# A change to a kernel

A Trainium2 kernel in Tile for eight cores. Each change is traced through the code before it is run; then its result is given, and at the end why.

## The inputs

From the reference program:

~~~python
kernel_name = 'mk_recurrent_d1_jaxref_r8_2ecb94'
~~~

The reference program's inputs, by name, type and shape, before any split over the cores:

~~~text
L0_attn_hidden_states: bfloat16 [8, 512, 256]
L0_attn_q_a_w: bfloat16 [192, 256]
L0_attn_q_a_ln_w: bfloat16 [192]
L0_attn_q_b_w: bfloat16 [3072, 192]
L0_attn_kv_a_w: bfloat16 [128, 256]
L0_attn_kv_a_ln_w: bfloat16 [64]
L0_attn_kv_b_w: bfloat16 [4096, 64]
L0_attn_o_w: bfloat16 [256, 2048]
L0_ffn_w1: bfloat16 [8, 256, 1024]
L0_ffn_b1: bfloat16 [8, 1024]
L0_ffn_w2: bfloat16 [8, 1024, 256]
L0_ffn_b2: bfloat16 [8, 256]
~~~

## The kernel

This version passes the check below. Parts that the changes do not touch are left out, as marked.

~~~python
import ml_dtypes
import numpy as np
import concourse.bass as bass
from concourse import mybir
G8 = [list(range(8))]
CORES = ("core_a", "core_b", "hbm")
BF = mybir.dt.bfloat16
FH = mybir.dt.float16
F32 = mybir.dt.float32
ACT = mybir.ActivationFunctionType
ALU = mybir.AluOpType
AX = mybir.AxisListType
BIG = 1.0e30
# ... lines 14 to 16 left out
        "L0_attn_q_b_w": (CORES, None),
        "L0_attn_kv_b_w": (CORES, None),
        "L0_attn_o_w": (None, CORES),
        "L0_ffn_w1": (CORES, None, None),
        "L0_ffn_b1": (CORES, None),
        "L0_ffn_w2": (CORES, None, None),
        "L0_ffn_b2": (CORES, None),
    }
def _tables():
    inv = 1.0 / 10000.0 ** (np.arange(0, 64, 2, dtype=np.float64) / 64)
    ang = np.outer(inv, np.arange(512))
# ... lines 28 to 34 stand in the diff
    def __init__(self, caps):
        self.caps, self.ops, self.users, self.pools = caps, [], {}, {k: [] for k in caps}
        self.free = dict.fromkeys(("PE", "V", "A", "P", "SP", "X", "D"), 0.0)
        self.table = None
    def buf(self, tag):
        b = (tag, len(self.users))
        self.users[b] = []
        return b
    def held(self, tag, until):
        b = self.buf(tag)
        self.pools[tag].append(b)
        self.users[b].append(dict(done=until, eng=None, lat=0.0))
        return b
    def op(self, key, engs, fn, deps=(), new=(), use=(), lat=0.0, table=None):
        o = dict(key=key, engs=engs, fn=fn, deps=[d for d in deps if d], new=list(new), lat=lat, table=table, done=None, eng=None)
        for b in list(new) + list(use):
            self.users[b].append(o)
        self.ops.append(o)
        return o
    def _after(self, o, eng):
        if o["eng"] is None:
            return o["done"]
        same = o["eng"] == eng and o["eng"] in ("PE", "SP")
        return o["done"] + o["lat"] + (0.0 if same else self.HOP.get(o["eng"], self.LAT))
    def run(self):
        left = list(self.ops)
        order = []
        while left:
            best = None
            for o in left:
# ... lines 65 to 67 left out
                for b in o["new"]:
# ... lines 69 to 74 left out
                for e, d in o["engs"].items():
# ... lines 76 to 80 left out
                t, e, d, _ = pick
# ... lines 82 to 84 left out
            _, o, e, t, d = best
# ... lines 86 to 92 left out
            order.append((o, e))
        self.span = max(o["done"] for o in self.ops)
        return order
def kernel(tc, ins, outs):
    nc = tc.nc
    with (
        tc.sbuf_pool(name="sb", bufs=1) as sb,
        tc.sbuf_pool(name="wk", bufs=2) as wk,
        tc.psum_pool(name="pg", bufs=2) as pg,
        tc.psum_pool(name="pst", bufs=3) as pst,
        tc.psum_pool(name="po", bufs=2) as po,
        tc.manual_schedule(),
    ):
        _body(tc, nc, ins, outs[0], sb, wk, pg, pst, po)
def _body(tc, nc, ins, out, sb, wk, pg, pst, po):
# ... lines 108 to 111 left out
    w1, b1, w2, b2 = ins["L0_ffn_w1"], ins["L0_ffn_b1"], ins["L0_ffn_w2"], ins["L0_ffn_b2"]
    V, S, T, P = nc.vector, nc.scalar, nc.tensor, nc.gpsimd
    const = nc.inline_tensor(_tables(), name="consts")
    g_send = nc.dram_tensor("g_send", [8, 64 * 256], BF)
    g_recv = nc.dram_tensor("g_recv", [8, 64 * 256], BF)
    xs = sb.tile([128, 4, 256], BF, name="xs")
    qb_n = sb.tile([128, 2, 192], BF, name="qb_n")
    qb_r = sb.tile([128, 192], BF, name="qb_r")
    kvb = sb.tile([128, 4, 64], BF, name="kvb")
    owt = sb.tile([128, 2, 256], BF, name="owt")
    qa = sb.tile([96, 2, 256], BF, name="qa")
    kva = sb.tile([128, 256], BF, name="kva")
    qlnb = sb.tile([96, 2], BF, name="qlnb")
    vec = sb.tile([16, 128], BF, name="vec")
    b2z = sb.tile([128, 256], BF, name="b2z")
    w1t = sb.tile([128, 2, 1024], BF, name="w1t")
    w2t = sb.tile([128, 8, 256], BF, name="w2t")
    cs = sb.tile([128, 1024], FH, name="cs")
    cos, sin = cs[:, 0:512], cs[:, 512:1024]
    epsln = sb.tile([128, 1], F32, name="epsln")
    epsrm = sb.tile([128, 1], F32, name="epsrm")
    lnsc = sb.tile([128, 1], F32, name="lnsc")
    zero = sb.tile([128, 1], F32, name="zero")
# ... lines 135 to 141 stand in the diff
    qbv = qbw.rearrange("(h d) q -> h d q", h=2)
    xv = x[0].rearrange("(t p) f -> p t f", p=128)
    P.memset(vec[:], 0.0)
    nc.scalar.dma_start(out=xs[:, 0:2, :], in_=xv[:, 0:2, :])
    nc.sync.dma_start(out=qa[:], in_=qaw.rearrange("(a p) f -> p a f", a=2))
    S.preload_act_table_set("natural_log_exp_and_others")
    nc.sync.dma_start(out=xs[:, 2:4, :], in_=xv[:, 2:4, :])
    nc.sync.dma_start(out=qb_n[:], in_=qbv[:, 0:128, :].rearrange("h d q -> d h q"))
    nc.sync.dma_start(out=kvb[:], in_=kvbw.rearrange("(s d) c -> d s c", d=128))
    nc.sync.dma_start(out=qb_r[0:64, :], in_=qbv[0, 128:192, :])
    with nc.allow_non_contiguous_dma("192 weights, one to a partition"):
# ... lines 153 to 156 left out
    nc.sync.dma_start(out=vec[0:8, :], in_=b1[0].rearrange("(a b) -> a b", a=8))
    nc.sync.dma_start(out=cs[:], in_=const[:, :])
    V.memset(identB[:], 1.0)
# ... lines 160 to 165 left out
    V.memset(mask[:], 0.0)
    P.affine_select(identB[:], identB[:], [[-1, 128]], ALU.is_equal, 0.0, base=0, channel_multiplier=1)
    P.tensor_copy(ident[:], identB[:])
    xr = sb.tile([128, 2, 512], BF, name="xr")
    xn = sb.tile([128, 4, 256], FH, name="xn")
    xT = sb.tile([128, 8, 2, 64], FH, name="xT")
    xF = sb.tile([128, 8, 2, 64], FH, name="xF")
    mv = sb.tile([128, 4, 2], F32, name="mv")
    vb = sb.tile([128, 4], BF, name="vb")
    rs = sb.tile([128, 4], F32, name="rs")
    st = sb.tile([128, 4, 6], F32, name="st")
    qmean = sb.tile([96, 2], F32, name="qmean")
    qc = sb.tile([96, 2, 256], FH, name="qc")
    qlnf = sb.tile([96, 2], F32, name="qlnf")
    vecT = sb.tile([128, 16], F32, name="vecT")
    WG = sb.tile([96, 2, 256], FH, name="WG")
    WGo = sb.tile([128, 256], FH, name="WGo")
    EW = sb.tile([96, 8, 2, 256], FH, name="EW")
    EWx = sb.tile([96, 2, 2, 8, 64], FH, name="EWx")
    EWo = sb.tile([128, 8, 256], FH, name="EWo")
# ... lines 186 to 192 stand in the diff
    rq = sb.tile([128, 512], F32, name="rq")
    rk = sb.tile([128, 512], F32, name="rk")
    tk = sb.tile([128, 2, 512], FH, name="tk")
    owT = sb.tile([128, 2, 256], BF, name="owT")
    hT = sb.tile([128, 8, 512], BF, name="hT")
# ... lines 198 to 205 stand in the diff
    plan.table = "ln"
    plan.free.update(V=1.9, A=2.2, P=1.2, X=0.0)
    COL, COLD = 0.00052, 0.00084
    tiles = {}
    def at(t):
        return dict(done=t, eng=None, lat=0.0)
    def copy(e, dst, src):
        (V.tensor_copy if e == "V" else S.copy)(dst, src)
    a_qa, a_x0, a_x1, a_qbn, a_kvb, a_qln, a_qbr, a_kva, a_vec, a_cs = map(at, (2.25, 2.85, 3.3, 3.8, 4.15, 4.75, 4.9, 5.4, 6.2, 7.2))
    def warm(e):
        pd = pst.tile([128, 512], F32, name="s_d", tag="s")
        for _ in range(6):
            T.matmul(pd[:], lhsT=wz[:, 0:128], rhs=wz[:], start=True, stop=True)
    op(-100, {"PE": 3.3}, warm, new=[buf("s")])
    o1 = op(-90, {"V": 0.8}, lambda e: V.tensor_reduce(qmean[:], qa[:], axis=AX.X, op=ALU.add), deps=[a_qa])
    o1 = o_mean = op(-80, {"V": 0.07}, lambda e: V.tensor_scalar(qmean[:], qmean[:], -1.0 / 256, None, ALU.mult), deps=[o1])
    def centre(e):
        if e == "V":
            V.tensor_tensor(qc[:], qa[:], qmean[:].unsqueeze(2).broadcast_to([96, 2, 256]), ALU.add)
        else:
            for a in range(2):
                S.activation(qc[:, a, :], qa[:, a, :], ACT.Identity, bias=qmean[:, a : a + 1])
    o1 = op(-80, {"V": 0.6, "A": 0.7}, centre, deps=[o1])
    def qtr(e):
        pk = tiles["qT"] = pg.tile([128, 1024], FH, name="g_q", tag="g")
        for c in range(2):
            for a in range(2):
                T.transpose(pk[:, 192 * c + 96 * a : 192 * c + 96 * a + 96], qc[:, a, 128 * c : 128 * c + 128], ident[0:96, 0:96])
    b = buf("g")
    o1 = qtr_ok = op(-80, {"PE": 0.45}, qtr, deps=[o1], new=[b])
    qaT_ok = op(-80, {"V": 0.26, "A": 0.37}, lambda e: copy(e, qaT[:].rearrange("p c f -> p (c f)"), tiles["qT"][:, 0:384]), deps=[o1], use=[b])
    bxr, xr_ok, prev = buf("o"), [], []
    for hf in range(2):
        def xtr(e, hf=hf):
            if hf == 0:
                tiles["xr"] = po.tile([128, 2, 512], BF, name="o_r", tag="o")
            for t in (2 * hf, 2 * hf + 1):
                for c in range(2):
                    T.transpose(tiles["xr"][:, c, 128 * t : 128 * t + 128], xs[:, t, 128 * c : 128 * c + 128], identB[:])
        o1 = op(-82 + hf, {"PE": 0.43}, xtr, deps=[(a_x0, a_x1)[hf]] + prev, new=[] if hf else [bxr], use=[bxr] if hf else [])
        prev = [o1]
        xr_ok.append(op(-82 + hf, {"V": 0.34, "A": 0.48}, lambda e, hf=hf: copy(e, xr[:, :, 256 * hf : 256 * hf + 256], tiles["xr"][:, :, 256 * hf : 256 * hf + 256]), deps=[o1], use=[bxr]))
# ... lines 248 to 252 left out
    vb_ok = op(-74, {"V": 0.07}, lambda e: V.tensor_scalar(vb[:], mv[:, :, 1], 192e-6, 192e-11, ALU.mult, ALU.add), deps=[ag])
    o1 = op(-74, {"A": 0.19}, lambda e: S.activation(rs[:], mv[:, :, 1], ACT.Ln, bias=epsln[:]), deps=[ag], table="ln")
    rs_ok = op(-74, {"A": 0.1}, lambda e: S.activation(rs[:], rs[:], ACT.Exp, scale=-0.5), deps=[o1], table="ln")
    xns = [op(-73, {"V": 0.26}, lambda e, t=t: V.tensor_scalar(xn[:, t, :], xs[:, t, :], mv[:, t, 0:1], rs[:, t : t + 1], ALU.subtract, ALU.mult), deps=[rs_ok]) for t in range(4)]
    bx, xT_ok = buf("o"), []
    prev = []
    for c in range(2):
        def ntr(e, c=c):
            if c == 0:
                tiles["xT"] = po.tile([128, 1024], FH, name="o_x", tag="o")
            for t in range(4):
                T.transpose(tiles["xT"][:, 512 * c + 128 * t : 512 * c + 128 * t + 128], xn[:, t, 128 * c : 128 * c + 128], ident[:])
        o1 = op(KEY["xn"], {"PE": 0.25}, ntr, deps=xns + prev, new=[] if c else [bx], use=[bx] if c else [])
        prev = [o1]
        xT_ok.append(op(KEY["xn"], {"V": 0.33}, lambda e, c=c: copy(e, xT[:, :, c, :], tiles["xT"][:, 512 * c : 512 * c + 512].rearrange("p (s f) -> p s f", s=8)), deps=[o1], use=[bx]))
    ql = op(-95, {"V": 0.07}, lambda e: V.tensor_copy(qlnf[:], qlnb[:]), deps=[a_qln])
    def wg1(e):
        pw = tiles["pw"] = pst.tile([128, 2, 128], F32, name="s_w", tag="s")
        for a in range(2):
            for h in range(2):
                T.matmul(pw[0:96, a, 64 * h : 64 * h + 64], lhsT=qb_n[:, h, 96 * a : 96 * a + 96], rhs=kvb[:, 2 * h, :], start=True, stop=True)
    def wg2(e):
        pr = tiles["pr"] = pg.tile([128, 2, 128], BF, name="gb", tag="g")
        for a in range(2):
            T.transpose(pr[0:96, a, :], qb_r[:, 96 * a : 96 * a + 96], identB[:])
    def scaled(e, dst, src, a):
        if e == "V":
            V.tensor_scalar(dst, src, qlnf[:, a : a + 1], None, ALU.mult)
        else:
            S.activation(dst, src, ACT.Copy, scale=qlnf[:, a : a + 1])
# ... lines 283 to 285 left out
    w1_ = op(-95, {"PE": 0.3}, wg1, deps=[a_qbn, a_kvb], new=[bw])
    w2_ = op(-95, {"PE": 0.25}, wg2, deps=[a_qbr], new=[br])
    wgs = []
    for a in range(2):
        wgs.append(op(-95, {"V": 0.2, "A": 0.25}, lambda e, a=a: scaled(e, WG[:, a, 0:128], tiles["pw"][0:96, a, :], a), deps=[w1_, ql], use=[bw]))
        wgs.append(op(-95, {"V": 0.2, "A": 0.25}, lambda e, a=a: scaled(e, WG[:, a, 128:256].rearrange("p (a h j) -> p h a j", a=2, h=2), split(tiles["pr"][0:96, a, :]), a), deps=[w2_, ql], use=[br]))
    def spread(e):
        with tc.collective(replica_groups=G8, shared_outs=[EW[:], xF[:]], sems=2) as cc:
            r0, r1 = cc.sems
            n0 = cc.remote_dma_broadcast_einops(EW[:].rearrange("p r a f -> p r (a f)"), WG[:].rearrange("p a f -> p (a f)"), remote_sem=r0, repeat=gather)
            n1 = cc.remote_dma_broadcast_einops(xF[:].rearrange("p s c f -> p s (c f)"), xT[:].rearrange("p s c f -> p s (c f)"), remote_sem=r1, rearrange="R p S f -> S p R f")
            cc.wait_inc(r0, n0, acquire=[EW[:]])
            cc.wait_inc(r1, n1, acquire=[xF[:]])
    sent = op(-71, {"X": 0.01}, lambda e: None, deps=wgs, lat=3.2)
    shared = op(-71, {"P": 0.3}, spread, deps=wgs + xT_ok + [at(4.7)])
# ... lines 301 to 307 stand in the diff
        P.memset(row0[0:1, :], 1.0)
        P.memset(CV[:, :, 64:66], 1.0)
    late_ok = op(-70, {"P": 1.2}, late)
    ewx = []
    for a in range(2):
        ewx.append(op(-81, {"V": 0.34}, lambda e, a=a: V.tensor_copy(EWx[:, a].rearrange("p k r f -> p r k f"), EW[:, :, a, 128:256].rearrange("p r (k f) -> p r k f", k=2)), deps=[sent, shared]))
    pqq = [buf("s"), buf("s")]
    def warmq(e):
        tiles["psq"] = po.tile([128, 512], F32, name="o_q", tag="o")
        for _ in range(4):
            T.matmul(tiles["psq"][:], lhsT=wz[:, 0:128], rhs=wz[:], start=True, stop=True)
    prev = []
    for hf in range(2):
        def qmm(e, hf=hf):
            if hf == 0:
                tiles["qq"] = [pst.tile([128, 512], F32, name="s_q", tag="s") for a in range(2)]
            for a in range(2):
                for c in range(2):
                    T.matmul(tiles["qq"][a][0:96, 256 * hf : 256 * hf + 256], lhsT=qaT[:, c, 96 * a : 96 * a + 96], rhs=xr[:, c, 256 * hf : 256 * hf + 256], start=c == 0, stop=c == 1)
        prev = [op(-81 + hf, {"PE": 0.45}, qmm, deps=[qaT_ok, xr_ok[hf]] + prev, new=[] if hf else pqq, use=pqq if hf else [])]
    def square(e, a):
        if e == "V":
            V.tensor_tensor(sqq[:, a, :], tiles["qq"][a][0:96, :], tiles["qq"][a][0:96, :], ALU.mult)
        else:
            S.activation(sqq[:, a, :], tiles["qq"][a][0:96, :], ACT.Square)
    sq = [op(-80, {"A": 0.48}, lambda e, a=a: square(e, a), deps=prev, use=[pqq[a]]) for a in range(2)]
    dm = op(-71, {"A": 0.1}, lambda e: nc.scalar.dma_start(out=w1t[:], in_=w1[0].rearrange("(c p) f -> p c f", p=128)), deps=sq + [at(6.8)], lat=3.6)
    w1_ok = dm
    owt_ok = op(-70, {"A": 0.1}, lambda e: nc.scalar.dma_start(out=owt[:], in_=ow.rearrange("(c p) d -> p c d", p=128)), deps=[dm], lat=1.0)
    dm = op(-69, {"A": 0.1}, lambda e: nc.scalar.dma_start(out=w2t[:], in_=w2[0].rearrange("(c p) f -> p c f", p=128)), deps=[owt_ok], lat=4.5)
    w2_ok = op(-68, {"SP": 0.4}, lambda e: nc.sync.dma_start(out=b2z[0:1, :], in_=b2[0:1, :]), deps=[dm, b2_z], lat=4.0)
    def sumsq(e, a):
        T.matmul(tiles["psq"][:], lhsT=o192[:], rhs=sqq[:, a, :], start=a == 0, stop=a == 1)
    def addvar(e):
        for t in range(4):
            T.matmul(tiles["psq"][:, 128 * t : 128 * t + 128], lhsT=vb[:, t : t + 1].broadcast_to([128, 128]), rhs=identB[:], start=False, stop=False)
    bsq = buf("o")
    o1 = op(-80, {"PE": 0.86}, warmq, deps=prev, new=[bsq])
    o1 = op(-80, {"PE": 0.25}, lambda e: sumsq(e, 0), deps=[sq[0], o1], use=[bsq])
    o1 = op(-80, {"PE": 0.22}, addvar, deps=[vb_ok, o1], use=[bsq])
    o1 = op(-80, {"PE": 0.25}, lambda e: sumsq(e, 1), deps=[sq[1], o1], use=[bsq])
    o1 = op(-80, {"A": 0.57}, lambda e: S.activation(rq[:], tiles["psq"][:], ACT.Ln, bias=zero[:], scale=1.0 / 192), deps=[o1], use=[bsq], table="ln")
    o1 = op(-80, {"A": 0.61}, lambda e: S.activation(rq[:], rq[:], ACT.Exp, scale=-0.5, bias=lnsc[:]), deps=[o1], table="ln")
    cq_ok = [op(-80, {"V": 0.6}, lambda e, a=a: V.tensor_tensor(cq[:, a, :], tiles["qq"][a][0:96, :], rq[0:96, :], ALU.mult), deps=[o1], use=[pqq[a]]) for a in range(2)]
    def kvtr(e):
        pk = tiles["kv"] = pst.tile([128, 1024], BF, name="y_t", tag="y", bufs=1)
        for c in range(2):
            T.transpose(pk[:, 128 * c : 128 * c + 128], kva[:, 128 * c : 128 * c + 128], identB[:])
    def kvev(e):
        pkv = tiles["kv"][:, 0:256].rearrange("p (c f) -> p c f", c=2)
        V.tensor_copy(kvT[:, :, 0:64], pkv[:, :, 0:64])
        V.tensor_scalar(kvT[:, :, 64:128], pkv[:, :, 64:128], -1.0, None, ALU.mult)
        V.tensor_copy(kvT[:, :, 128:192], pkv[:, :, 0:64])
        V.tensor_copy(kvT[:, :, 192:224], pkv[:, :, 96:128])
        V.tensor_scalar(kvT[:, :, 224:256], pkv[:, :, 64:96], -1.0, None, ALU.mult)
    b = buf("y")
    o1 = op(KEY["kv"], {"PE": 0.22}, kvtr, deps=[a_kva], new=[b])
    kv_ok = op(KEY["kv"], {"V": 0.62}, kvev, deps=[o1], use=[b])
    bk0, bk1 = buf("s"), buf("y")
    def kmm(e, i):
        tiles["kk", i] = pst.tile([128, 512], F32, name="s_k", tag="s") if i == 0 else pst.tile([128, 512], F32, name="y_k", tag="y", bufs=1)
        for c in range(2):
            T.matmul(tiles["kk", i][:], lhsT=kvT[:, c, 128 * i : 128 * i + 128], rhs=xT[:, :, c, :], start=c == 0, stop=c == 1)
    km = [op(KEY["kv"], {"PE": 0.45}, lambda e, i=i: kmm(e, i), deps=[kv_ok] + xT_ok, new=[(bk0, bk1)[i]]) for i in range(2)]
    def ksquare(e):
        if e == "V":
            V.tensor_tensor(sqk[:], tiles["kk", 0][:], tiles["kk", 0][:], ALU.mult)
        else:
            S.activation(sqk[:], tiles["kk", 0][:], ACT.Square)
    o1 = op(KEY["kv"], {"A": 0.48}, ksquare, deps=[km[0]], use=[bk0])
    def ksum(e):
        T.matmul(tiles["pss"][:], lhsT=o64[:], rhs=sqk[:], start=True, stop=True)
    def warmk(e):
        tiles["pss"] = po.tile([128, 512], F32, name="o_k", tag="o")
        for _ in range(3):
            T.matmul(tiles["pss"][:], lhsT=wz[:, 0:128], rhs=wz[:], start=True, stop=True)
    b = buf("o")
    o2 = op(KEY["kv"], {"PE": 0.7}, warmk, deps=km, new=[b])
    o1 = op(KEY["kv"], {"PE": 0.26}, ksum, deps=[o1, o2, late_ok], use=[b])
    o1 = op(KEY["kv"], {"A": 0.57}, lambda e: S.activation(rk[0:64, :], tiles["pss"][0:64, :], ACT.Ln, bias=epsrm[0:64]), deps=[o1], use=[b], table="ln")
    rk_ok = op(KEY["kv"], {"A": 0.53}, lambda e: S.activation(rk[0:64, :], rk[0:64, :], ACT.Exp, scale=-0.5), deps=[o1], table="ln")
    def vecs(e):
        pv = tiles["pv"] = pg.tile([128, 512], F32, name="g_v", tag="g")
        T.matmul(pv[:, 0:9], lhsT=vec[0:9, :], rhs=identB[0:9, 0:9], start=True, stop=True)
    b = buf("g")
    o1 = op(-62, {"PE": 0.15}, vecs, deps=[a_vec], new=[b])
    vec_ok = op(-62, {"V": 0.07}, lambda e: V.tensor_copy(vecT[:, 0:9], tiles["pv"][:, 0:9]), deps=[o1], use=[b])
    vec_ok = op(-62, {"V": 0.07}, lambda e: V.tensor_scalar(vecT[0:64, 8:9], vecT[0:64, 8:9], -1.0, None, ALU.mult), deps=[vec_ok])
    cs_ok = a_cs
    k1 = op(KEY["keys"], {"V": 0.6}, lambda e: V.tensor_tensor(tk[64:128, 0, :], tiles["kk", 0][64:128, :], cos[64:128, :], ALU.mult), deps=[km[0], cs_ok], use=[bk0])
    k2 = op(KEY["keys"], {"V": 0.6}, lambda e: V.tensor_tensor(tk[64:128, 1, :], tiles["kk", 1][64:128, :], sin[64:128, :], ALU.mult), deps=[km[1], cs_ok], use=[bk1])
    k3 = op(KEY["keys"], {"V": 0.66}, lambda e: V.scalar_tensor_tensor(KT[0:64, :], tiles["kk", 0][0:64, :], vecT[0:64, 8:9], rk[0:64, :], ALU.mult, ALU.mult), deps=[rk_ok, vec_ok], use=[bk0])
# ... lines 400 to 416 stand in the diff
        b = buf("g")
        def up(e, f=f):
            ph = tiles["h", f] = pg.tile([128, 512], F32, name="g_h", tag="g")
            for c in range(2):
                T.matmul(ph[:], lhsT=w1t[:, c, 128 * f : 128 * f + 128], rhs=xF[:, :, c, :], start=c == 0, stop=c == 1)
        m = op(KEY["up"] + KEY["up1"] * f, {"PE": 1024 * COL}, up, deps=[xF_ok, w1_ok], new=[b])
        gelus.append(op(KEY["up"] + KEY["up1"] * f, {"A": 0.57}, lambda e, f=f: S.activation(hT[:, f, :], tiles["h", f][:], ACT.Gelu, bias=vecT[:, f : f + 1]), deps=[m, vec_ok, table], use=[b], table="gelu"))
    gelus = [op(KEY["up"] + 50, {"A": 0.0}, lambda e: S.preload_act_table_set("exp_and_others"), deps=gelus, table="exp")]
# ... lines 425 to 432 stand in the diff
            b = buf("s")
            def mm(e, G=G, k=k):
                pab = tiles["r", G, k] = pst.tile([128, 512], F32, name="s_r", tag="s")
                project(pab[:], lambda a: EWx[:, a, k, 2 * G : 2 * G + 2, :].rearrange("p r f -> p (r f)"))
            def ev(e, G=G, k=k):
                if k == 0:
                    tiles["ab", G] = wk.tile([128, 2, 512], FH, name="ab")
                copy(e, tiles["ab", G][:, k, :], tiles["r", G, k][:])
            m = op(KEY["rope"] + 4 * G, {"PE": 1024 * COL}, mm, deps=cq_ok + ewx, new=[b])
            evs.append(op(KEY["rope"] + 4 * G, {"A": 0.48, "V": 0.6}, ev, deps=[m] + evs, new=[bab] if k == 0 else [], use=[b] + ([bab] if k else [])))
        def m1(e, G=G):
            tt = tiles["tt", G] = wk.tile([128, 4, 512], FH, name="tt")
            V.tensor_tensor(tt[:, 0:2, :], tiles["ab", G][:], cos.unsqueeze(1).broadcast_to([128, 2, 512]), ALU.mult)
        def m2(e, G=G):
# ... lines 447 to 456 stand in the diff
        o4 = op(KEY["rope"] + 4 * G, {"P": 1.1, "V": 0.34}, add, deps=[o1, o2], use=[btt])
# ... lines 458 to 488 stand in the diff
            for c in range(2):
                T.transpose(pt[:, 256 * h + 128 * c : 256 * h + 128 * c + 128], owt[:, c, 128 * h : 128 * h + 128], identB[:])
    def ow3(e):
        pwo = tiles["wo"] = pg.tile([128, 512], F32, name="gwo", tag="g")
        for h in range(2):
            T.matmul(pwo[64 * h : 64 * h + 64, 0:256], lhsT=kvb[:, 2 * h + 1, :], rhs=owT[:, h, :], start=True, stop=True)
    def ow5(e):
        with tc.collective(replica_groups=G8, shared_outs=[EWo[:]], sems=1) as cc:
            (r,) = cc.sems
            n = cc.remote_dma_broadcast_einops(EWo[:], WGo[:], remote_sem=r, repeat=gather)
            cc.wait_inc(r, n, acquire=[EWo[:]])
    b1_, b2_ = buf("g"), buf("g")
    w_ = op(KEY["ow"], {"PE": 0.3}, ow1, deps=[owt_ok], new=[b1_])
    w_ = op(KEY["ow"], {"V": 0.34, "A": 0.48}, lambda e: copy(e, owT[:].rearrange("p a b -> p (a b)"), tiles["ow"][:, 0:512]), deps=[w_], use=[b1_])
    w_ = op(KEY["ow"], {"PE": 0.3}, ow3, deps=[w_], new=[b2_])
    w_ = op(KEY["ow"], {"V": 0.34}, lambda e: V.tensor_scalar(WGo[:], tiles["wo"][:, 0:256], 0.5, None, ALU.mult), deps=[w_], use=[b2_])
    wo_done = op(KEY["ow"], {"P": 2.4}, ow5, deps=[w_] + nope_dmas, lat=1.0)
# ... lines 506 to 509 left out
    for tt_ in range(4):
        for part in range(3):
            def down(e, tt_=tt_, part=part):
                if not yf:
                    yf[0] = pst.tile([128, 512], F32, name="y_all", tag="y", bufs=1)
                pfi = yf[0][:, 256:512]
                if part == 0:
                    T.matmul(pfi, lhsT=row0[:], rhs=b2z[:], start=True, stop=False)
                for f in ((0, 1), (2, 3, 4), (5, 6, 7))[part]:
                    T.matmul(pfi, lhsT=hT[:, f, 128 * tt_ : 128 * tt_ + 128], rhs=w2t[:, f, :], start=False, stop=f == 7)
            prev = op(KEY["down"] + KEY["down1"] * (3 * tt_ + part), {"PE": 768 * COL}, down, deps=[prev, w2_ok, late_ok] + gelus + (gates[-2:] if part == 0 else []), new=[by] if first else [])
            first = False
        t1 = op(KEY["down"] + KEY["down1"] * 3 * tt_, {"A": 0.27}, lambda e, tt_=tt_: S.activation(yt[:, tt_, :], yf[0][:, 256:512], ACT.Tanh, scale=0.5), deps=[prev], table="exp")
        t2 = op(KEY["down"] + KEY["down1"] * 3 * tt_, {"V": 0.34}, lambda e, tt_=tt_: V.scalar_tensor_tensor(g2[:, tt_, :], yt[:, tt_, :], 1.0, yf[0][:, 256:512], ALU.add, ALU.mult), deps=[t1])
        gates += [t1, t2]
    def send_gate(e):
        with tc.collective(replica_groups=G8, shared_outs=[g_recv[:, :]], sems=1) as cc:
            (r,) = cc.sems
            n = cc.remote_dma_broadcast_einops(
                g_recv[:, :].rearrange("s c -> (s c)"), g_send[:, :].rearrange("s c -> (s c)"),
                remote_sem=r, rearrange="R (S c) -> S (R c)")
            cc.wait_inc(r, n, acquire=[g_recv[:, :]])
# ... lines 532 to 612 stand in the diff
        def norm(e, t=t, g=g):
            O = tiles["O", t, g] = wk.tile([128, 4, 64], FH, name="O", bufs=3)
            V.tensor_tensor(O[:], tiles["o", t, g][:, :, 0:64], tiles["rc", t, g][:].unsqueeze(2).broadcast_to([128, 4, 64]), ALU.mult)
        def otr(e, t=t, g=g):
            spare = t == TILES[-1] and g > 1
            pOT = tiles["ot", t, g] = (pst if spare else po).tile([128, 8, 128], FH, name="o7", tag="s" if spare else "o")
            for r in range(2):
# ... lines 620 to 632 stand in the diff
        r_ = op(n + KEY["ot"], {"PE": 256 * COL}, otr, deps=[r_], new=[bo], use=[gr["O"]])
        r_ = op(n + KEY["ot"], {"V": 0.2, "A": 0.27}, otev, deps=[r_], new=[bot], use=[bo])
        if g == 0:
            pos = TILES.index(t)
            ydeps = [] if pos == 3 else [outs_[TILES[pos - 1]], yprev] if pos else gates
            ylast = [buf("s")] if pos == 3 else []
        yprev = op(n + KEY["proj"], {"PE": 512 * COL}, proj, deps=[r_, wo_done] + (ydeps if g == 0 else [yprev]), new=ylast if g == 0 else [], use=[bot] + (ylast if g else []))
        if g < 3:
            continue
        def out1(e, t=t):
            ys = tiles["ys", t] = sb.tile([128, 256], F32, name="ys%d" % t)
            half = 256 * (TILES.index(t) % 2)
            V.tensor_tensor(ys[:], tiles["y", t][:, half : half + 256], gg[:, t, :], ALU.mult)
        def out2(e, t=t):
            yo = tiles["yo", t] = sb.tile([128, 256], BF, name="yo%d" % t)
            (P if e == "P" else V).tensor_tensor(yo[:], tiles["ys", t][:], xs[:, t, :], ALU.add)
        def out3(e, t=t):
            ya = tiles["ya", t] = sb.tile([128, 8, 256], BF, name="ya%d" % t)
            halves = [slice(0, 64), slice(64, 128)] if t == TILES[-1] else [slice(0, 128)]
# ... lines 652 to 655 left out
        def out4(e, t=t):
            if t == TILES[-1]:
# ... lines 658 to 662 left out
        r_ = op(n + KEY["out"], {"V": 0.34} if t == TILES[-1] else {"P": 0.7}, out2, deps=[r_])
        r_ = op(n + KEY["out"], {"P": 0.3}, out3, deps=[r_, last_send], lat=0.4)
        last_send = op(n, {"D": 1.46}, lambda e: None, deps=[r_], lat=0.8)
        r_ = op(n, {"SP": 0.4}, out4, deps=[last_send], lat=0.65)
        plan.end = op(n, {"D": 1.56}, lambda e: None, deps=[r_], lat=1.4)
# ... lines 668 to 670 left out
~~~

## The check

Each version is built for the chip and then run in the instruction-level simulator with its race detector on. The run must end, and the outputs must be finite and agree with the reference within bounds. A version can fail by a data race, a semaphore race, a deadlock, NaN or inf, wrong values, a read of memory that it has not written, or a refusal by the build. The simulator fills memory that was never written with NaN and refuses most reads of bytes that still belong to an earlier tile. Tile gives a tile its slot at its first write; tiles of one tag take their slots in the order in which the code first writes them, while other ready work may be reordered; a deadlock over slots is found when the kernel is built.

## Change 1, to the kernel above

~~~diff
--- before.py
+++ after.py
@@ -28,7 +28,6 @@
     return np.concatenate([np.tile(np.cos(ang), (4, 1)), np.tile(np.sin(ang), (4, 1))], 1).astype(np.float16)
 TILES = (3, 2, 1, 0)
 ADDED = (1, 0)
-HEADS = {3: 2, 2: 2, 1: 4, 0: 4}
 KEY = dict(early=0.377, kv=-71.733, xn=-70.416, keys=-18.374, up=-5.252, up1=-1.033, rope=-20.381, nope=-11.259, ow=-1.636, down=0.812, down1=0.869, score=-2.677, max=-1.452, exp=0.966, tr=-0.169, ev=6.442, pv=-1.971, norm=-3.934, ot=-2.93, proj=5.686, out=1.349, bias=0.063, alpha=0.001)
 class _Plan:
     HOP, LAT = {"PE": 0.2}, 0.13
@@ -135,7 +134,7 @@
     wz = sb.tile([128, 512], BF, name="wz")
     identB = sb.tile([128, 128], BF, name="identB")
     ident = sb.tile([128, 128], FH, name="identH")
-    mask = sb.tile([128, 512], BF, name="mask")
+    mask = sb.tile([128, 960], BF, name="mask")
     row0 = sb.tile([128, 128], BF, name="row0")
     o192 = sb.tile([96, 128], BF, name="o192")
     o64 = sb.tile([128, 128], BF, name="o64")
@@ -186,7 +185,7 @@
     qaT = sb.tile([128, 2, 192], FH, name="qaT")
     kvT = sb.tile([128, 2, 256], FH, name="kvT")
     KT = sb.tile([128, 512], FH, name="KT")
-    CV = sb.tile([128, 4, 66], FH, name="CV")
+    CV = sb.tile([128, 8, 66], FH, name="CV")
     cq = sb.tile([96, 2, 512], FH, name="cq")
     sqq = sb.tile([96, 2, 512], BF, name="sqq")
     sqk = sb.tile([128, 512], BF, name="sqk")
@@ -198,8 +197,8 @@
     g2 = sb.tile([128, 4, 256], BF, name="g2")
     yt = sb.tile([128, 4, 256], BF, name="yt")
     gg = sb.tile([128, 4, 256], BF, name="gg")
-    Q = sb.tile([128, 16, 512], FH, name="Q")
-    ropes = [sb.tile([128, 2, 2, 512], FH, name="ropes%d" % k) for k in range(2)]
+    Q = sb.tile([128, 8, 1024], FH, name="Q")
+    ropes = [sb.tile([128, 2, 8, 2, 64], FH, name="ropes%d" % k) for k in range(2)]
     gather = "R p f -> S p R f"
     plan = _Plan(dict(s=3, g=2, o=2, y=1, ab=2, tt=2, nT=4, neg=3, pp=3, pt_=3, O=3, OT=6))
     op, buf = plan.op, plan.buf
@@ -301,7 +300,8 @@
     xF_ok = op(-71, {"X": 0.01}, lambda e: None, deps=[shared, sent], lat=2.0)
     b2_z = op(-70, {"P": 0.3}, lambda e: P.memset(b2z[:], 0.0), deps=[shared])
     def late(e):
-        P.affine_select(mask[:, 384:512], mask[:, 384:512], [[-1, 128]], ALU.is_ge, BIG, base=0, channel_multiplier=1)
+        for k in (0, 64):
+            P.affine_select(mask[k : k + 64, 448:512], mask[k : k + 64, 448:512], [[-1, 64]], ALU.is_ge, BIG, base=0, channel_multiplier=1)
         P.memset(o64[:], 0.0)
         P.memset(o64[0:64, :], 1.0 / 64)
         P.memset(row0[:], 0.0)
@@ -400,17 +400,21 @@
     k4 = op(KEY["keys"], {"V": 0.34, "P": 0.62}, lambda e: (P if e == "P" else V).tensor_tensor(KT[64:128, :], tk[64:128, 0, :], tk[64:128, 1, :], ALU.add), deps=[k1, k2])
     k5 = late_ok
     def values(e):
-        tiles["cv"] = pg.tile([128, 4, 64], FH, name="gb8", tag="g")
+        cv = tiles["cv"] = pg.tile([128, 8, 64], FH, name="gb8", tag="g")
         for j in range(4):
-            T.transpose(tiles["cv"][:, j, :], KT[0:64, 128 * j : 128 * j + 128], ident[0:64, 0:64])
+            T.transpose(cv[:, j, :], KT[0:64, 128 * j : 128 * j + 128], ident[0:64, 0:64])
+        for k in (0, 64):
+            T.transpose(cv[k : k + 64, 4, :], KT[0:64, 0:64], ident[0:64, 0:64])
+        for j in range(1, 4):
+            T.transpose(cv[:, 4 + j, :], KT[0:64, 128 * j - 64 : 128 * j + 64], ident[0:64, 0:64])
     def values2(e):
         if e == "V":
             V.tensor_scalar(CV[:, :, 0:64], tiles["cv"][:], -1.0, None, ALU.mult)
         else:
             S.activation(CV[:, :, 0:64], tiles["cv"][:], ACT.Copy, scale=-1.0)
     bcv = buf("g")
-    cv1 = op(-4, {"PE": 0.35}, values, deps=[k3], new=[bcv])
-    cv2 = op(-4, {"V": 0.33, "A": 0.3}, values2, deps=[cv1], use=[bcv])
+    cv1 = op(-4, {"PE": 0.6}, values, deps=[k3], new=[bcv])
+    cv2 = op(-4, {"V": 0.6, "A": 0.5}, values2, deps=[cv1], use=[bcv])
     gelus = []
     table = op(-59, {"A": 0.0}, lambda e: S.preload_act_table_set("gelu_and_others"), deps=[rk_ok, rs_ok], table="gelu")
     for f in range(8):
@@ -425,8 +429,10 @@
     def project(dst, w):
         for a in range(2):
             T.matmul(dst, lhsT=w(a), rhs=cq[:, a, :], start=a == 0, stop=a == 1)
+    def blocks(v):
+        return v.rearrange("p (j q) -> p j q", j=8)
     nope_dmas = []
-    pieces, heads = {}, {h: [k3, k4] for h in range(16)}
+    pieces, heads = {}, {h: [k3, k4] for h in range(8)}
     for G in range(4):
         bab, btt, evs = buf("ab"), buf("tt"), []
         for k in range(2):
@@ -447,10 +453,10 @@
             V.tensor_tensor(tiles["tt", G][:, 2:4, :], tiles["ab", G][:], sin.unsqueeze(1).broadcast_to([128, 2, 512]), ALU.mult)
         def sub(e, G=G):
             tt = tiles["tt", G]
-            (P if e == "P" else V).tensor_tensor(ropes[G // 2][:, 0, G % 2, :], tt[:, 0, :], tt[:, 3, :], ALU.subtract)
+            (P if e == "P" else V).tensor_tensor(ropes[G // 2][:, 0, :, G % 2, :], blocks(tt[:, 0, :]), blocks(tt[:, 3, :]), ALU.subtract)
         def add(e, G=G):
             tt = tiles["tt", G]
-            (P if e == "P" else V).tensor_tensor(ropes[G // 2][:, 1, G % 2, :], tt[:, 1, :], tt[:, 2, :], ALU.add)
+            (P if e == "P" else V).tensor_tensor(ropes[G // 2][:, 1, :, G % 2, :], blocks(tt[:, 1, :]), blocks(tt[:, 2, :]), ALU.add)
         o1 = op(KEY["rope"] + 4 * G, {"V": 0.6}, m1, deps=evs + [cs_ok], new=[btt], use=[bab])
         o2 = op(KEY["rope"] + 4 * G, {"V": 0.6}, m2, deps=[o1], use=[bab, btt])
         o3 = op(KEY["rope"] + 4 * G, {"P": 1.1, "V": 0.34}, sub, deps=[o1, o2], use=[btt])
@@ -458,31 +464,27 @@
         pieces[G] = (o3, o4)
         if G % 2:
             k2_ = G // 2
-            Qg = Q[:].rearrange("p (g h) q -> p g h q", h=4)
             for hh in range(4):
                 for k in range(2):
-                    d = op(KEY["rope"] + 4 * G + hh, {"SP": 0.55}, lambda e, hh=hh, k=k, k2_=k2_, Qg=Qg: nc.sync.dma_start(out=Qg[64 + 32 * k : 96 + 32 * k, 2 * k2_ : 2 * k2_ + 2, hh, :], in_=ropes[k2_][32 * hh : 32 * hh + 32, k, :, :]),
+                    d = op(KEY["rope"] + 4 * G + hh, {"SP": 0.55}, lambda e, hh=hh, k=k, k2_=k2_: nc.sync.dma_start(out=Q[64 + 32 * k : 96 + 32 * k, 4 * k2_ + hh, :], in_=ropes[k2_][32 * hh : 32 * hh + 32, k, :, :, :].rearrange("p j r q -> p (j r q)")),
                            deps=[pieces[G - 1][k], pieces[G][k]], lat=2.2)
-                    for g in range(2):
-                        heads[4 * (2 * k2_ + g) + hh].append(d)
+                    heads[4 * k2_ + hh].append(d)
         bnt, evs = buf("nT"), []
         for k in range(2):
             b = buf("s")
             def mm(e, G=G, k=k):
                 pn = tiles["n", G, k] = pst.tile([128, 512], F32, name="s_n", tag="s")
-                project(pn[:], lambda a: EW[:, 2 * G + k, a, 0:128])
+                project(pn[:], lambda a: EW[:, 4 * (G // 2) + G % 2 + 2 * k, a, 0:128])
             def ev(e, G=G, k=k):
                 if k == 0:
-                    tiles["nT", G] = wk.tile([128, 2, 512], FH, name="nT", bufs=4)
-                copy(e, tiles["nT", G][:, k, :], tiles["n", G, k][:])
+                    tiles["nT", G] = wk.tile([128, 8, 2, 64], FH, name="nT", bufs=4)
+                copy(e, tiles["nT", G][:, :, k, :], blocks(tiles["n", G, k][:]))
             m = op(KEY["nope"] + 4 * G, {"PE": 1024 * COL}, mm, deps=cq_ok + [sent, shared], new=[b])
             evs.append(op(KEY["nope"] + 4 * G, {"A": 0.48, "V": 0.6}, ev, deps=[m] + evs, new=[bnt] if k == 0 else [], use=[b] + ([bnt] if k else [])))
         for h in range(2):
-            Qv = Q[:, 4 * G : 4 * G + 4, :].rearrange("p (r h) q -> p r h q", h=2)
-            d = op(KEY["nope"] + 4 * G, {"P": 0.6}, lambda e, G=G, h=h, Qv=Qv: nc.gpsimd.dma_start(out=Qv[0:64, :, h, :], in_=tiles["nT", G][64 * h : 64 * h + 64, :, :]), deps=evs, use=[bnt], lat=2.2)
+            d = op(KEY["nope"] + 4 * G, {"P": 0.6}, lambda e, G=G, h=h: nc.gpsimd.dma_start(out=Q[0:64, 2 * G + h, :], in_=tiles["nT", G][64 * h : 64 * h + 64, :, :, :].rearrange("p j r q -> p (j r q)")), deps=evs, use=[bnt], lat=2.2)
             nope_dmas.append(d)
-            for r in range(2):
-                heads[4 * G + 2 * r + h].append(d)
+            heads[2 * G + h].append(d)
     def ow1(e):
         pt = tiles["ow"] = pg.tile([128, 1024], BF, name="gb2", tag="g")
         for h in range(2):
@@ -532,81 +534,107 @@
     d = op(5, {"SP": 0.55}, lambda e: nc.sync.dma_start(out=g_send[:, :].rearrange("(b s) (c f) -> (s c) b f", s=2, c=64), in_=g2[:]), deps=gates, lat=2.2)
     d = op(5, {"P": 1.8}, send_gate, deps=[d, wo_done], lat=1.2)
     gate = op(5, {"SP": 0.55}, lambda e: nc.sync.dma_start(out=gg[:], in_=g_recv[:, :].rearrange("(t s) (c f) -> (s c) t f", s=2, c=64)), deps=[d], lat=2.5)
-    items = [(t, h, HEADS[t]) for t in TILES for h in range(0, 16, HEADS[t])]
-    per_bank = {3: 1, 2: 1, 1: 2, 0: 4}
+    items = []
+    for t in TILES:
+        for g in range(4):
+            if t > 1:
+                items += [(t, g, [[(hf, 0)], [(hf, 1)]]) for hf in (1, 0)]
+            else:
+                items.append((t, g, [[(1, 0), (1, 1)], [(0, 0), (0, 1)]] if t else [[(1, 0), (1, 1), (0, 0), (0, 1)]]))
     group, yprev, outs_, last_send = {}, None, {}, d
-    for n, (t, h0, nh) in enumerate(items):
-        kn, per = 128 * (t + 1), min(nh, per_bank[t])
-        w = nh * kn
-        parts = nh // per
+    for n, (t, g, parts) in enumerate(items):
+        added = t in ADDED
+        col, idx, w = {}, {}, 0
+        for u in sum(parts, []):
+            col[u], idx[u] = w, len(idx)
+            w += 64 * (2 * t + 1 + u[0])
         bneg, bpp, bg, bpt = buf("neg"), buf("pp"), buf("g"), buf("pt_")
         mxs, exps, trs = [], [], []
-        for part in range(parts):
+        for part, us in enumerate(parts):
             b = buf("s")
-            c0 = part * per * kn
-            def score(e, n=n, part=part, t=t, h0=h0, kn=kn, per=per):
+            c0 = col[us[0]]
+            sizes = [64 * (2 * t + 1 + hf) for hf, _ in us]
+            cols = sum(sizes)
+            def score(e, n=n, part=part, t=t, g=g, us=us, col=col, c0=c0):
                 pS = tiles["s", n, part] = pst.tile([128, 512], F32, name="s_s", tag="s")
-                for k in range(per):
-                    lhsT = Q[:, h0 + part * per + k, 128 * t : 128 * t + 128]
-                    b0, b1 = k * kn, k * kn + kn
-                    if t not in ADDED:
-                        T.matmul(pS[:, b0:b1], lhsT=lhsT, rhs=KT[:, 0:kn], start=True, stop=True)
+                for hf, h in us:
+                    j = 2 * t + hf
+                    lhsT = Q[:, 2 * g + h, 128 * j : 128 * j + 128]
+                    b0 = col[hf, h] - c0
+                    full, last = KT[:, 0 : 64 * j], KT[:, 64 * j : 64 * j + 64]
+                    bf, bl = (b0 + 64, b0) if (hf, h) == (0, 1) else (b0, b0 + 64 * j)
+                    if j and bl > bf and t not in ADDED:
+                        T.matmul(pS[:, b0 : b0 + 64 * j + 64], lhsT=lhsT, rhs=KT[:, 0 : 64 * j + 64], start=True, stop=True)
                         continue
-                    if t:
-                        T.matmul(pS[:, b0 : b1 - 128], lhsT=lhsT, rhs=KT[:, 0 : kn - 128], start=True, stop=True)
-                    T.matmul(pS[:, b1 - 128 : b1], lhsT=lhsT, rhs=KT[:, kn - 128 : kn], start=True, stop=False)
-                    T.matmul(pS[:, b1 - 128 : b1], lhsT=identB[:], rhs=mask[:, 384:512], start=False, stop=True)
-            def rowmax(e, n=n, part=part, t=t, kn=kn, per=per):
+                    if j:
+                        T.matmul(pS[:, bf : bf + 64 * j], lhsT=lhsT, rhs=full, start=True, stop=True)
+                    T.matmul(pS[:, bl : bl + 64], lhsT=lhsT, rhs=last, start=True, stop=t not in ADDED)
+                    if t in ADDED:
+                        T.matmul(pS[:, bl : bl + 64], lhsT=identB[:], rhs=mask[:, 448:512], start=False, stop=True)
+            def rowmax(e, n=n, part=part, t=t, us=us, col=col, idx=idx, c0=c0):
                 if part == 0:
                     tiles["neg", n] = (t not in ADDED and wk.tile([128, 1024], F32, name="neg", bufs=3), wk.tile([128, 4], F32, name="nm", bufs=3))
                 neg, nm = tiles["neg", n]
-                if t in ADDED:
-                    V.tensor_reduce(nm[:, part * per : part * per + per], tiles["s", n, part][:, 0 : per * kn].rearrange("p (h k) -> p h k", h=per), axis=AX.X, op=ALU.min)
-                    return
-                for k in range(per):
-                    i = part * per + k
-                    V.tensor_tensor_reduce(neg[:, i * kn : i * kn + kn], tiles["s", n, part][:, k * kn : k * kn + kn], mask[:, 512 - kn : 512], 1.0, 3.0e38, ALU.add, ALU.min, nm[:, i : i + 1])
-            def expo(e, n=n, part=part, t=t, kn=kn, per=per):
+                for hf, h in us:
+                    kn, c, i = 64 * (2 * t + 1 + hf), col[hf, h], idx[hf, h]
+                    pS = tiles["s", n, part]
+                    m0 = 448 if (hf, h) == (0, 1) else 512 - kn
+                    if t not in ADDED:
+                        V.tensor_tensor_reduce(neg[:, c : c + kn], pS[:, c - c0 : c - c0 + kn], mask[:, m0 : m0 + kn], 1.0, 3.0e38, ALU.add, ALU.min, nm[:, i : i + 1])
+                    elif h == 0:
+                        V.tensor_reduce(nm[:, i : i + 2], pS[:, c - c0 : c - c0 + 2 * kn].rearrange("p (h k) -> p h k", h=2), axis=AX.X, op=ALU.min)
+            def expo(e, n=n, part=part, t=t, us=us, col=col, idx=idx, c0=c0):
                 if part == 0:
                     tiles["pp", n] = wk.tile([128, 1024], FH, name="pp", bufs=3)
                 neg, nm = tiles["neg", n]
-                for k in range(per):
-                    i = part * per + k
-                    src = tiles["s", n, part][:, k * kn : k * kn + kn] if t in ADDED else neg[:, i * kn : i * kn + kn]
-                    S.activation(tiles["pp", n][:, i * kn : i * kn + kn], src, ACT.Exp, scale=-1.0, bias=nm[:, i : i + 1])
-            def trans(e, n=n, part=part, kn=kn, per=per):
+                for hf, h in us:
+                    kn, c, i = 64 * (2 * t + 1 + hf), col[hf, h], idx[hf, h]
+                    src = tiles["s", n, part][:, c - c0 : c - c0 + kn] if t in ADDED else neg[:, c : c + kn]
+                    S.activation(tiles["pp", n][:, c : c + kn], src, ACT.Exp, scale=-1.0, bias=nm[:, i : i + 1])
+            def trans(e, n=n, part=part, t=t, us=us, col=col):
                 if part == 0:
                     tiles["pt", n] = pg.tile([128, 1024], FH, name="g_t", tag="g")
-                for j in range(part * per * kn, (part + 1) * per * kn, 128):
-                    T.transpose(tiles["pt", n][:, j : j + 128], tiles["pp", n][:, j : j + 128], ident[:])
-            hs = [d for h in range(h0 + part * per, h0 + part * per + per) for d in heads[h]]
-            added = t in ADDED
-            sc = op(n + KEY["score"], {"PE": per * (kn + 128 * added) * COL}, score, deps=hs, new=[b])
-            mx = op(n + KEY["max"], {"V": per * kn / 960 + 0.075 * (1 if added else per)}, rowmax, deps=[sc, late_ok] + mxs, new=[bneg] if part == 0 else [], use=[b] + ([bneg] if part else []))
-            ex = op(n + KEY["exp"], {"A": per * (kn * 0.000833 + (0.143 if added else 0.186))}, expo, deps=[mx] + exps + gelus, new=[bpp] if part == 0 else [], use=[bneg] + ([bpp] if part else []) + ([b] if added else []), table="exp")
+                pp, pt = tiles["pp", n], tiles["pt", n]
+                for hf, h in us:
+                    kn, c = 64 * (2 * t + 1 + hf), col[hf, h]
+                    if (hf, h) == (0, 1):
+                        c += 64
+                    for k in range(t + hf):
+                        b = col[hf, 0] + 128 * (h * (t + hf) + k)
+                        T.transpose(pt[:, b : b + 128], pp[:, c + 128 * k : c + 128 * k + 128], ident[:])
+                    if hf == 0 and h == 1:
+                        b = col[0, 0] + 256 * t
+                        T.transpose(pt[:, b : b + 128], pp[:, c - 128 : c], ident[:])
+            hs = [d for _, h in us for d in heads[2 * g + h]]
+            sc = op(n + KEY["score"], {"PE": (cols + 64 * added * len(us)) * COL}, score, deps=hs, new=[b])
+            mx = op(n + KEY["max"], {"V": cols / 960 + 0.075 * (len(us) / 2 if added else 1)}, rowmax, deps=[sc, late_ok] + mxs, new=[bneg] if part == 0 else [], use=[b] + ([bneg] if part else []))
+            ex = op(n + KEY["exp"], {"A": cols * 0.000833 + len(us) * (0.143 if added else 0.186)}, expo, deps=[mx] + exps + gelus, new=[bpp] if part == 0 else [], use=[bneg] + ([bpp] if part else []) + ([b] if added else []), table="exp")
             mxs.append(mx)
             exps.append(ex)
-            tr = op(n + KEY["tr"], {"PE": per * kn * COL}, trans, deps=[ex] + trs[-1:], new=[bg] if part == 0 else [], use=[bpp] + ([bg] if part else []))
+            tr = op(n + KEY["tr"], {"PE": cols * COL}, trans, deps=[ex] + trs[-1:], new=[bg] if part == 0 else [], use=[bpp] + ([bg] if part else []))
             trs.append(tr)
         def evac(e, n=n, w=w):
             tiles["ptS", n] = wk.tile([128, 1024], FH, name="pt_", bufs=3)
             copy(e, tiles["ptS", n][:, 0:w], tiles["pt", n][:, 0:w])
         ev = op(n + KEY["ev"], {"V": w / 1920 + 0.065, "A": w * 0.000833 + 0.05}, evac, deps=trs, new=[bpt], use=[bg])
-        if h0 % 4 == 0:
+        head = n == 0 or items[n - 1][:2] != (t, g)
+        if head:
             group = dict(o=buf("o"), O=buf("O"), pvs=[])
         gr = group
-        def pv(e, n=n, t=t, h0=h0, nh=nh):
-            if h0 % 4 == 0:
-                tiles["o", t, h0 // 4] = po.tile([128, 4, 66], F32, name="o6", tag="o")
-            pO = tiles["o", t, h0 // 4]
-            for i in range(nh):
-                for j in range(t + 1):
-                    b = 128 * (i * (t + 1) + j)
-                    T.matmul(pO[:, h0 % 4 + i, :], lhsT=tiles["ptS", n][:, b : b + 128], rhs=CV[:, j, :], start=j == 0, stop=j == t)
-        gr["pvs"].append(op(n + KEY["pv"], {"PE": nh * (t + 1) * 68 * COL}, pv, deps=[ev, cv2, k5] + gr["pvs"], new=[gr["o"]] if h0 % 4 == 0 else [], use=[bpt] + ([gr["o"]] if h0 % 4 else [])))
-        if (h0 + nh) % 4:
+        def pv(e, n=n, t=t, g=g, head=head, parts=parts, col=col):
+            if head:
+                tiles["o", t, g] = po.tile([128, 4, 66], F32, name="o6", tag="o")
+            pO, pt = tiles["o", t, g], tiles["ptS", n]
+            for hf, h in sum(parts, []):
+                for k in range(t + hf):
+                    b = col[hf, 0] + 128 * (h * (t + hf) + k)
+                    T.matmul(pO[:, 2 * hf + h, :], lhsT=pt[:, b : b + 128], rhs=CV[:, k, :], start=k == 0, stop=hf == 1 and k == t)
+                if hf == 0:
+                    b = col[0, 0] + 256 * t
+                    T.matmul(pO[:, h, :], lhsT=pt[64 * h : 64 * h + 64, b : b + 128], rhs=CV[64 * h : 64 * h + 64, t + 4 * h, :], start=t == 0, stop=True)
+        gr["pvs"].append(op(n + KEY["pv"], {"PE": len(idx) * (t + 1) * 68 * COL}, pv, deps=[ev, cv2, k5] + gr["pvs"], new=[gr["o"]] if head else [], use=[bpt] + ([] if head else [gr["o"]])))
+        if n + 1 < len(items) and items[n + 1][:2] == (t, g):
             continue
-        g = h0 // 4
         def rec(e, t=t, g=g):
             rc = tiles["rc", t, g] = wk.tile([128, 4], F32, name="rc", bufs=4)
             V.reciprocal(rc[:], tiles["o", t, g][:, :, 64])
@@ -620,13 +648,13 @@
                 T.transpose(pOT[:, r, :], tiles["O", t, g][:, 2 * r : 2 * r + 2, :].rearrange("p a c -> p (a c)"), ident[:])
         def otev(e, t=t, g=g):
             OT = tiles["OT", t, g] = wk.tile([128, 2, 128], FH, name="OT", bufs=6)
-            copy(e, OT[:], tiles["ot", t, g][:, 0:2, :])
+            copy(e, OT[:].rearrange("p r (f q) -> p f r q", f=2), tiles["ot", t, g][:, 0:2, :].rearrange("p f (r q) -> p f r q", r=2))
         def proj(e, t=t, g=g):
             half = 256 * (TILES.index(t) % 2)
             if g == 0:
                 tiles["y", t] = pst.tile([128, 512], F32, name="s_y", tag="s") if t == TILES[-1] else yf[0]
             for r in range(2):
-                T.matmul(tiles["y", t][:, half : half + 256], lhsT=tiles["OT", t, g][:, r, :], rhs=EWo[:, 2 * g + r, :], start=g == 0 and r == 0, stop=g == 3 and r == 1)
+                T.matmul(tiles["y", t][:, half : half + 256], lhsT=tiles["OT", t, g][:, r, :], rhs=EWo[:, 4 * (g // 2) + g % 2 + 2 * r, :], start=g == 0 and r == 0, stop=g == 3 and r == 1)
         bo, bot = buf("s" if t == TILES[-1] and g > 1 else "o"), buf("OT")
         r_ = op(n + KEY["norm"], {"V": 0.09}, rec, deps=gr["pvs"], use=[gr["o"]])
         r_ = op(n + KEY["norm"], {"V": 0.34}, norm, deps=[r_], new=[gr["O"]], use=[gr["o"]])
~~~

### Trace

1. The hunks, in order.
 - `HEADS` goes.
 - `mask` grows from 512 to 960 columns and `CV` from 4 to 8 slots.
 - `Q` becomes [128, 8, 1024] and `ropes` [128, 2, 8, 2, 64], both with the same bytes as before.
 - `late` makes a 64-wide triangle on each partition half.
 - `values` writes eight transposed slots into one "g" tile.
 - `sub`, `add`, the rope DMAs and the nope DMAs use (block, r, q) order; `EW` cores are re-paired.
 - `items`, `score`, `rowmax`, `expo`, `trans`, `evac` and `pv` work on units (hf, h) of 64 queries by two heads.
 - `otev` permutes, and `proj` picks other `EWo` cores.
 - No semaphore, pool or tag changes.

2. Heads. The old rope DMA gave index (2·k2_+g, hh), that is head 8·k2_+4g+hh. The new one puts r = G%2 in the free order under slot 4·k2_+hh, so the slot holds heads 8·k2_+hh+4r. The nope side uses core 4(G//2)+G%2+2k, and that core's head h is 8(G//2)+2(G%2)+4k+h. It goes to slot 2G+h with r = k. For G=3, k=1, h=0: core 7, head 14, slot 6; the rope gives slot 4+2, r=1, head 8+2+4=14. They match.

3. DMA shapes. `Q[64+32k:96+32k, slot, :]` is [32, 1024], and the source `ropes[...][.., k, :, :, :]` flattens 8·2·64 = 1024 contiguous elements. The nope source is [64, 1024] from an nT tile of the same size. Each slot's dependencies are collected in `heads[4 * k2_ + hh]` and `heads[2 * G + h]`, with slots 0 to 7 all covered. This closes.

4. Mask extents. For (0,1), `m0 = 448`; with t=3, kn=448, so columns 448:896 are read, inside 960. For (1,h) with t=3, m0=0 and the slice ends at 512. `V.memset(mask[:], 0.0)` fills all the rest. Is the triangle right on partitions 64 to 127? With base=0 it is right if the channel index starts at the slice. The Trainium skill does not say how that index counts, so this stays an unproven risk.

5. `score`. For t=3, unit (0,1): b0=0, bl=0, bf=64, so the last block comes first and the 384 full columns follow, 448 in all, under 512. For t=1, part 0 holds 2·256=512 columns and part 1 holds 2·192. For t=0, units at 0, 128, 256 and 320 make 384. The mask matmul with `start=False` directly follows the `start=True` one on the same columns, so no other start clears those bits in between. With j=0, `KT[:, 0 : 0]` is formed but never passed to an instruction. Whether forming it is refused is not shown.

6. `rowmax` and `expo`. `col[u], idx[u] = w, len(idx)` evaluates the right side first, so idx runs 0, 1, 2, 3. With added masks, h==0 reduces both heads into nm[i:i+2], adjacent because units come in pairs. The unadded case writes `neg` at c, at most 1024 columns. Each exp reads what its own unit wrote.

7. `trans`, t=3, hf=0: col (0,0)=0 and (0,1)=448. Head 0 gives b=0, 128, 256; head 1 has c=512 and gives b=384, 512, 640. The joint chunk is pp[384:512] into b=768: head 0's last 64 columns, then head 1's last block. Total is 896 = w. For t=1: b=512, 640 and 768, with pp[640:768] as the joint chunk. For t=0: b=0, 128, then pp[256:384] into 256, total 384. `evac` therefore reads only written columns.

8. `values`. Slot 4 is written on both halves from keys 0:64. Slots 5 to 7 get KT[128j-64 : 128j+64], so their partitions 64 to 127 hold keys 128j to 128j+63. For h=1, `CV[64:128, t + 4]` is exactly block 2t; for h=0, `CV[0:64, t]` is the same block. The tile is 8·64·2 = 1024 bytes, inside a bank. The two slot-4 transposes share input rows 0 to 63 and differ in column tile, which is permitted. `P.memset(CV[:, :, 64:66], 1.0)` covers all eight slots.

9. `pv`, operand rows. The new line is `lhsT=pt[64 * h : 64 * h + 64, b : b + 128], rhs=CV[64 * h : 64 * h + 64, t + 4 * h, :]`. Both operands start on the same partition, so the operand is legal. K is 64: h=0 uses array rows 0 to 63, h=1 rows 64 to 127. Both outputs `pO[:, h, :]` span 128 partitions of the one bank of `o6`, 66 fp32 columns each.

10. Can these two run at once? At t=0 the unit order is (1,0), (1,1), (0,0), (0,1). The first two are K=128. For hf=0, `range(t + hf)` is empty, so the instruction of (0,0) on rows 0 to 63 is followed directly by that of (0,1) on rows 64 to 127. They are two row tiles of one tiling mode, writing the same bank and all four quadrants at disjoint columns. At t≥1 full K=128 matmuls stand between the two, so t=0 is the adjacent case; it comes once in each of the four groups.

11. Does something order them? The Trainium skill's PSUM page states that different row tiles may not access one PSUM bank at the same time and that software must synchronize them. It reports a hardware collision for two TensorE writes from different row tiles into one bank and quadrant, at four or more fp32 columns. Here there are 66. Its TensorE page adds that matmuls on different row groups run concurrently, with starts about 4 ns apart, though they start and end in program order. Disjoint columns do not help, since collision goes by bank and quadrant.

12. Could Tile have placed a wait? Between two TensorE instructions Tile gives queue order only, and that is not enough across row tiles. Both matmuls are issued in one `pv` call, inside one op, with no instruction of another engine between them. Nothing printed keeps them apart.

13. Accumulation bits in `pO`. Each unit's group finishes before the next `start=True`, and the K=64 tail of a unit directly follows its own K=128 matmuls. Sums of finished units keep their data, since only bits are cleared. Values would be right if the writes were apart.

14. Output side. `pOT[:, r, :]` has hf as r, partitions (h c), free (r q). `otev` swaps to OT[:, r, 64f+q], positions in order. `proj` core 4(g//2)+g%2+2r holds heads 2·core+h, matching step 2.

15. Slots and space. Items stay 8+8+4+4=24, and the tags per item are as before. `group` opens on `head` and closes when the next item has another (t, g). SBUF grows by 896+528 bytes per partition; the total cannot be formed from the printed lines.

16. Weighing. Layout, masks, transposes and head pairing hold together. The affine channel index in step 4 and the empty slice in step 5 are open, but no printed line shows them wrong. The one rule broken is in step 10: adjacent matmuls on row tiles 0 and 64 into the `o6` bank for t=0, unordered on every schedule. The forecast is a PSUM bank conflict, reported as a data race. The remaining chance of a pass lies in the detector taking queue order on TensorE as enough.

Verdict before the run: it fails with a data race (chance of passing: 38 in 100).

### Result

The version failed with a data race.

~~~text
concourse.bass_interp.WorkerRaceCondition: Worker process crashed during simulation: 1 (exit code 1), 2 (exit code 1), 3 (exit code 1), 4 (exit code 1), 5 (exit code 1), 6 (exit code 1), 7 (exit code 1), 8 (exit code 1)
Worker 1 raised bass_rust.PsumBankConflict: PSUM bank conflict (core 0): PE WRITE(o6_587) and the earlier PE WRITE(o6_587) both use PSUM bank 7, partitions 0-31, and nothing orders them: the earlier instruction is PE instruction #342 and engine PE is only synchronized with PE instructions through #302. PSUM collision: two Tensor Engine matmuls from different row tiles (stationary operands at SBUF partitions 0 and 64, tiling mode 64x128) write the same PSUM bank quadrant (partitions 0-127 and 0-127) without ordering. The PE array runs different row tiles of one tiling mode concurrently; on trn2 [cut]
Prior Instruction I-603 :  PE Matmult out=[dt.float32@o6_587_set:[[264, 128], [1, 66]]] in=[dt.float16@CV_179_set+198:[[528, 64], [1, 66]], dt.float16@pt__585_set+768:[[1024, 64], [1, 128]]] start_tensor_calc=False stop_tensor_calc=True tile_size=(64, 128) tile_position=(0, 0) ldweights=False  layer=timed_kernel
Current Instruction I-607 :  PE Matmult out=[dt.float32@o6_587_set+66:[[264, 128], [1, 66]]] in=[dt.float16@CV_179_set+34254:[[528, 64], [1, 66]], dt.float16@pt__585_set+66304:[[1024, 64], [1, 128]]] start_tensor_calc=False stop_tensor_calc=True tile_size=(64, 128) tile_position=(64, 0) ldweights=False  update:S[PE_88]+=8 layer=timed_kernel
Prior Instruction Traceback:
File "kernel.py", line 105, in kernel
_body(tc, nc, ins, outs[0], sb, wk, pg, pst, po)
File "kernel.py", line 697, in _body
o["fn"](e)
File "kernel.py", line 634, in pv
T.matmul(pO[:, h, :], lhsT=pt[64 * h : 64 * h + 64, b : b + 128], rhs=CV[64 * h : 64 * h + 64, t + 4 * h, :], start=t == 0,
~~~

## Trying a fix

Step 10 names the fault, but the reported pair is t=3: CV+198 is slot 3, and +34254 is partition 64, slot 7. The K=128 matmuls between I-603 and I-607 gave no ordering. Padding both tails with zeros to K=128 removes the row tiles; no bank is spare for separate outputs.

~~~diff
--- before.py
+++ after.py
@@ -186,5 +186,5 @@
     kvT = sb.tile([128, 2, 256], FH, name="kvT")
     KT = sb.tile([128, 512], FH, name="KT")
-    CV = sb.tile([128, 8, 66], FH, name="CV")
+    CV = sb.tile([128, 12, 66], FH, name="CV")
     cq = sb.tile([96, 2, 512], FH, name="cq")
     sqq = sb.tile([96, 2, 512], BF, name="sqq")
@@ -410,10 +410,15 @@
     def values2(e):
         if e == "V":
-            V.tensor_scalar(CV[:, :, 0:64], tiles["cv"][:], -1.0, None, ALU.mult)
+            V.tensor_scalar(CV[:, 0:8, 0:64], tiles["cv"][:], -1.0, None, ALU.mult)
         else:
-            S.activation(CV[:, :, 0:64], tiles["cv"][:], ACT.Copy, scale=-1.0)
+            S.activation(CV[:, 0:8, 0:64], tiles["cv"][:], ACT.Copy, scale=-1.0)
+    def values3(e):
+        V.tensor_copy(CV[0:64, 8:12, :], CV[0:64, 0:4, :])
+        V.memset(CV[0:64, 4:8, :], 0.0)
+        V.memset(CV[64:128, 8:12, :], 0.0)
     bcv = buf("g")
     cv1 = op(-4, {"PE": 0.6}, values, deps=[k3], new=[bcv])
     cv2 = op(-4, {"V": 0.6, "A": 0.5}, values2, deps=[cv1], use=[bcv])
+    cv2 = op(-4, {"V": 0.9}, values3, deps=[cv2, late_ok])
     gelus = []
     table = op(-59, {"A": 0.0}, lambda e: S.preload_act_table_set("gelu_and_others"), deps=[rk_ok, rs_ok], table="gelu")
@@ -632,5 +637,5 @@
                 if hf == 0:
                     b = col[0, 0] + 256 * t
-                    T.matmul(pO[:, h, :], lhsT=pt[64 * h : 64 * h + 64, b : b + 128], rhs=CV[64 * h : 64 * h + 64, t + 4 * h, :], start=t == 0, stop=True)
+                    T.matmul(pO[:, h, :], lhsT=pt[:, b : b + 128], rhs=CV[:, t + 8 - 4 * h, :], start=t == 0, stop=True)
         gr["pvs"].append(op(n + KEY["pv"], {"PE": len(idx) * (t + 1) * 68 * COL}, pv, deps=[ev, cv2, k5] + gr["pvs"], new=[gr["o"]] if head else [], use=[bpt] + ([] if head else [gr["o"]])))
         if n + 1 < len(items) and items[n + 1][:2] == (t, g):
~~~

Every `pv` matmul now has K=128, so no two row tiles meet in `o6`. Slots 8 to 11 keep only the lower partitions and slots 4 to 7 only the upper ones, including the ones columns, so the other head adds exact zeros. `late` precedes the zeroing through `late_ok`. CV grows by 528 bytes per partition, the total being unprinted. The triangle on partitions 64 to 127 and a changed plan order remain risks, smaller than the fault removed. Chance of passing: 82 in 100.

The patched version passed the check.

The run confirms that with every `pv` matmul at K=128 the check finds no conflict and the values agree; the patched version was not run on a chip. The patch cures the fault and keeps the units of 64 queries. It gives up the K=64 tails and adds 528 bytes per partition, one copy and two memsets. The edge from `late_ok` to `values3` and the larger CV had no run of their own.

## Why change 1 failed

The rule is in the message and on the Trainium skill's PSUM page: different row tiles of one tiling mode must not write one bank quadrant unordered, disjoint columns or not. Before the change every matmul in `pv` contracted all 128 partitions, so there was no second row tile and queue order was enough.

A chip would likely be harmed: at t=0 the two tails are adjacent, 66 columns each, and the page measures error 1004 from four columns on. Whether the intervening matmuls would shield the t=3 pair on a chip is not settled.

The trace in hindsight. The forecast was right. Step 11 decided it, with step 12 closing the escape: queue order on TensorE is not enough across row tiles. One place is wrong. Step 16 limits the fault to "adjacent matmuls on row tiles 0 and 64 into the `o6` bank for t=0"; the reported pair is at t=3 with three K=128 matmuls between, which the check does not count as ordering. Step 10's remark that such matmuls stand between at t≥1 is true but does not clear those tiles. The doubts of step 4, the triangle's channel index, and step 5, the empty slice, stand unchanged in the patched version, so they were no fault in the simulator. No second fault was named.

To carry over. When a change slices the contraction rows of matmuls so that they fall on different row tiles, check whether two of them write one PSUM bank quadrant with nothing that orders them. Queue order, or full-height matmuls between them, did not count as ordering here.
